# A change to a kernel

A Trainium2 kernel in Tile for eight cores. Each change is traced through the code before it is run; then its result is given, and at the end why.

## The inputs

From the reference program:

~~~python
kernel_name = 'mk_xattn_ffn_d1_seqx_r4_78718a'
~~~

The reference program's inputs, by name, type and shape, before any split over the cores:

~~~text
x: bfloat16 [4, 512, 512]
ctx_512: bfloat16 [4, 512, 128]
L0_xattn_W0: bfloat16 [8, 128, 64]
L0_xattn_a_self0: bfloat16 [8, 64]
L0_xattn_a_neigh0: bfloat16 [8, 64]
L0_xattn_b0: bfloat16 [8, 64]
L0_xattn_W1: bfloat16 [8, 512, 64]
L0_xattn_a_self1: bfloat16 [8, 64]
L0_xattn_a_neigh1: bfloat16 [8, 64]
L0_xattn_b1: bfloat16 [8, 64]
L0_ffn_gate_w: bfloat16 [64, 512]
L0_ffn_gate_up_proj: bfloat16 [64, 512, 384]
L0_ffn_down_proj: bfloat16 [64, 192, 512]
L0_ffn_shared_gate_w: bfloat16 [384, 512]
L0_ffn_shared_up_w: bfloat16 [384, 512]
L0_ffn_shared_down_w: bfloat16 [512, 384]
~~~

## The kernel

This version passes the check below.

~~~python
import ml_dtypes
import numpy as np
import concourse.bass as bass
import concourse.tile as tile
from concourse import mybir
from concourse.libnrt import PhysicalAddress, get_dma_mask_from_physical
from concourse.kernels.custom_comms.operand import DstId, remote_transfer
from concourse.kernels.custom_comms.mesh import (
    tile_mesh_reducescatter_device,
    tile_mesh_allgather_device,
)
from concourse.kernels.custom_comms.subchip_allgather import plan
BF, F32, U32 = mybir.dt.bfloat16, mybir.dt.float32, mybir.dt.uint32
ACT, ALU, AX = mybir.ActivationFunctionType, mybir.AluOpType, mybir.AxisListType
GROUPS = [list(range(8))]
P = 128
HI = 8 * 65
FT = HI + 8 * 64
XW = FT + 16
def input_shard_spec():
    all8 = ("core_a", "core_b", "hbm")
    ab = ("core_a", "core_b")
    return {
        "x": (ab, "hbm", None),
        "ctx_512": (ab, None, None),
        "L0_ffn_gate_up_proj": (all8, None, None),
        "L0_ffn_down_proj": (all8, None, None),
    }
def _consts():
    c = np.zeros((P, 8 + 1 + 128 + 1), np.float32)
    k = np.arange(P)
    e, ch = k // 16, k % 16
    c[:, 0:8] = e[:, None] == np.arange(8)[None, :]
    c[:, 8] = ch * 128 - 4096
    c[:, 9:137] = np.arange(128)[None, :]
    c[:, 137] = k
    b = np.zeros((P, 2, P), ml_dtypes.bfloat16)
    b[:, 0] = np.eye(P)
    b[:, 1] = (e[:, None] == e[None, :]) & (ch[:, None] < ch[None, :])
    s = np.zeros((P, 8, P), ml_dtypes.bfloat16)
    for h in range(8):
        s[h, h] = s[8 + h, h] = 1
    return c, b, s
def kernel(tc: tile.TileContext, ins: dict, outs: list) -> None:
    nc = tc.nc
    x, ctx = ins["x"], ins["ctx_512"]
    out = outs[0]
    W = {k[3:]: v for k, v in ins.items() if k.startswith("L0_")}
    xg = nc.dram_tensor("xg_all", [2048, 512], BF, kind="Internal")
    rt = nc.dram_tensor("rt_all", [8, 2048], F32, kind="Internal")
    partial = nc.dram_tensor("partial_sum", [2048 + P, 512], BF, kind="Internal")
    ctab, cbf, csel = (nc.inline_tensor(v, name=n) for v, n in zip(_consts(), ("ctab", "cbf", "csel")))
    with (
        tc.sbuf_pool(name="const", bufs=1) as cp,
        tc.sbuf_pool(name="work", bufs=2) as wp,
        tc.sbuf_pool(name="att", bufs=3) as ap_,
        tc.psum_pool(name="ps", bufs=1) as pp,
    ):
        half = nc.sync.partition_id() % 2
        own_off = nc.sync.snap(half * 256)
        par_off = nc.sync.snap(256 - half * 256)
        def psum(name, tag="mm", shape=(P, 512), dt=F32):
            bufs = {"mm": 1, "mg": 1}.get(tag, 2)
            return pp.tile(list(shape), dt, name=name, tag=tag, bufs=bufs)
        bc = {}
        w0 = cp.tile([P, 8, 64], BF, name="w0")
        nc.scalar.dma_start(out=w0[:], in_=W["xattn_W0"].rearrange("h f o -> f h o"))
        def load_bc(q, n):
            t = cp.tile([P, 512], BF, name="bc_" + n)
            q.dma_start(out=t[:], in_=W["xattn_" + n].rearrange("h o -> (h o)").partition_broadcast(P))
            bc[n] = t
        def load_row(q, n):
            t = cp.tile([1, 512], BF, name="row_" + n)
            q.dma_start(out=t[:], in_=W["xattn_" + n].rearrange("h o -> (h o)").unsqueeze(0))
            bc[n] = t
        cbt = cp.tile([P, 2, P], BF, name="cbt")
        idb, ltb = cbt[:, 0], cbt[:, 1]
        load_bc(nc.scalar, "a_neigh0")
        nc.gpsimd.dma_start(out=cbt[:], in_=cbf[:])
        load_bc(nc.scalar, "a_self0")
        ctxr = cp.tile([P, 2, 2, 128], BF, name="ctxr")
        nc.sync.dma_start(
            out=ctxr[:, 0], in_=ctx[0, bass.ds(own_off, 256), :].rearrange("(p j) f -> p j f", j=2))
        nc.sync.dma_start(
            out=ctxr[:, 1], in_=ctx[0, bass.ds(par_off, 256), :].rearrange("(p j) f -> p j f", j=2))
        xm = cp.tile([P, 2, 2, 256], BF, name="xm")
        xv = x[0].rearrange("(p j) f -> p j f", j=2)
        nc.sync.dma_start(out=xm[:, :, 0], in_=xv[:, :, bass.ds(own_off, 256)])
        nc.sync.dma_start(out=xm[:, :, 1], in_=xv[:, :, bass.ds(par_off, 256)])
        load_row(nc.sync, "b0")
        load_bc(nc.gpsimd, "a_neigh1")
        load_bc(nc.gpsimd, "a_self1")
        xc = cp.tile([P, 2, 512], BF, name="xc")
        nc.sync.dma_start(out=xc[:], in_=xv)
        w1 = cp.tile([P, 4, 8, 64], BF, name="w1")
        for c in range(4):
            nc.sync.dma_start(
                out=w1[:, c], in_=W["xattn_W1"][:, c * P:(c + 1) * P, :].rearrange("h p o -> p h o"))
        load_row(nc.sync, "b1")
        sel = cp.tile([P, 8, P], BF, name="sel")
        nc.sync.dma_start(out=sel[:], in_=csel[:])
        ct = cp.tile([P, 138], F32, name="ct")
        nc.sync.dma_start(out=ct[:], in_=ctab[:])
        gw = cp.tile([64, 512], BF, name="gw")
        nc.sync.dma_start(out=gw[:], in_=W["ffn_gate_w"][:, :])
        sgu = cp.tile([P, 2, 3, 512], BF, name="sgu")
        nc.sync.dma_start(out=sgu[:, 0], in_=W["ffn_shared_gate_w"].rearrange("(c p) f -> p c f", p=P))
        nc.sync.dma_start(out=sgu[:, 1], in_=W["ffn_shared_up_w"].rearrange("(c p) f -> p c f", p=P))
        sd = cp.tile([P, 4, 384], BF, name="sd")
        nc.sync.dma_start(out=sd[:], in_=W["ffn_shared_down_w"].rearrange("(c p) f -> p c f", p=P))
        zt = cp.tile([P, 512], BF, name="zt")
        nc.gpsimd.memset(zt[:], 0.0)
        nc.sync.dma_start(out=partial[:, :].rearrange("(p r) f -> p r f", p=P),
                          in_=zt[:].unsqueeze(1).to_broadcast([P, 17, 512]))
        wgu = cp.tile([P, 8, 4, 384], BF, name="wgu")
        wdn = cp.tile([96, 8, 2, 512], BF, name="wdn")
        for e in range(0, 8, 2):
            nc.sync.dma_start(
                out=wgu[:, e:e + 2],
                in_=W["ffn_gate_up_proj"][e:e + 2].rearrange("e (c p) f -> p e c f", p=P))
        for e in range(0, 8, 4):
            nc.sync.dma_start(
                out=wdn[:, e:e + 4],
                in_=W["ffn_down_proj"][e:e + 4].rearrange("e (c p) f -> p e c f", p=96))
        mhalf = cp.tile([P, 2], F32, name="mhalf")
        nc.gpsimd.memset(mhalf[:], -0.5)
        onesr = cp.tile([1, P], BF, name="onesr")
        nc.gpsimd.memset(onesr[:], 1.0)
        g1 = cp.tile([P, 2, P, 2], BF, name="g1")
        nc.gpsimd.memset(g1[:], 0.0)
        f0 = cp.tile([P, 4, FT], BF, name="f0", tag="f0gx")
        xo = cp.tile([P, 2, XW], BF, name="xo")
        xp = cp.tile([P, 2, XW], BF, name="xp")
        nc.gpsimd.memset(f0[:, :, 0:HI].rearrange("p c (h w) -> p c h w", h=8)[:, :, :, 64:65], 1.0)
        nc.gpsimd.memset(xo[:, :, 0:HI].rearrange("p c (h w) -> p c h w", h=8)[:, :, :, 64:65], 1.0)
        def rstd(out, var):
            ve = wp.tile([P, 1], F32, name="ve")
            nc.vector.tensor_scalar(out=ve[:], in0=var, scalar1=1e-5, scalar2=None, op0=ALU.add)
            nc.gpsimd.tensor_tensor(out=out, in0=ve[:], in1=mhalf[:, 0:1], op=ALU.pow)
        def transposes(dst, srcs, eng=None):
            pt = psum("pt", "pt", (P, 4, P), BF)
            m = srcs[0].shape[0]
            for i, s in enumerate(srcs):
                nc.tensor.transpose(pt[:, i, 0:m], s, idb[0:m, 0:m])
            src = pt[:, 0:len(srcs), 0:m]
            if len(dst.shape) == 4:
                src = src.rearrange("p (c q) m -> p c q m", c=dst.shape[1])
            (eng or nc.vector).tensor_copy(out=dst, in_=src)
        def wa_of(wa, wt, c, i, n, eng):
            tmp = wp.tile([P, 8, 64], F32, name="watmp")
            eng.tensor_tensor(out=tmp[:], in0=wt, in1=bc[n][:].rearrange("p (h o) -> p h o", h=8), op=ALU.mult)
            with nc.allow_low_precision("scores"):
                nc.vector.tensor_reduce(out=wa[:, c, i * 8:i * 8 + 8], in_=tmp[:], axis=AX.X, op=ALU.add)
        wa0 = cp.tile([P, 1, 16], BF, name="wa0")
        wa_of(wa0, w0[:], 0, 1, "a_neigh0", nc.vector)
        wa_of(wa0, w0[:], 0, 0, "a_self0", nc.vector)
        ctxT = cp.tile([P, 4, P], BF, name="ctxT")
        transposes(ctxT[:], [ctxr[:, c // 2, c % 2] for c in range(4)])
        ctxTn = ctxT[:].rearrange("f (a j) m -> f a m j", a=2)
        sn0 = cp.tile([P, 2, 8], F32, name="sn0")
        ps = psum("s0", "mm", (P, 128))
        for j in range(2):
            nc.tensor.matmul(ps[:, 8 * j:8 * j + 8], ctxT[:, j], wa0[:, 0, 0:8], start=True, stop=True)
        nc.vector.tensor_scalar(out=sn0[:].rearrange("p j h -> p (j h)"), in0=ps[:, 0:16], scalar1=-0.8,
                                scalar2=None, op0=ALU.mult)
        M = cp.tile([P, 2, 512], F32, name="M")
        M3 = cp.tile([P, 2, 3, 512], BF, name="M3")
        for j in range(2):
            xmj = xm[:, j].rearrange("p a m -> p (a m)")
            st = wp.tile([P, 6], F32, name="bnst")
            nc.vector.bn_stats(out=st[:], in_=xmj)
            mv = wp.tile([P, 2], F32, name="mv")
            nc.vector.bn_aggr(out=mv[:], in_=st[:])
            rs = wp.tile([P, 1], F32, name="rs")
            rstd(rs[:], mv[:, 1:2])
            nc.vector.tensor_scalar(out=M[:, j], in0=xmj, scalar1=mv[:, 0:1], scalar2=rs[:],
                                    op0=ALU.subtract, op1=ALU.mult)
            nc.vector.tensor_scalar(out=M[:, j], in0=M[:, j], scalar1=1.0, scalar2=1e10,
                                    op0=ALU.subtract, op1=ALU.mult)
        def split_M(j):
            t = wp.tile([P, 512], F32, name="mt")
            nc.scalar.copy(out=M3[:, j, 0], in_=M[:, j])
            nc.vector.tensor_tensor(out=t[:], in0=M[:, j], in1=M3[:, j, 0], op=ALU.subtract)
            nc.scalar.copy(out=M3[:, j, 1], in_=t[:])
            nc.vector.tensor_tensor(out=M3[:, j, 2], in0=t[:], in1=M3[:, j, 1], op=ALU.subtract)
        def split_feat(dst, mms, bias):
            ps = psum("feat")
            for i, (l, r) in enumerate(mms):
                nc.tensor.matmul(ps[:], l, r, start=(i == 0), stop=False)
            nc.tensor.matmul(ps[:], onesr[:], bias, start=False, stop=True)
            pv = ps[:].rearrange("p (h o) -> p h o", h=8)
            hi = dst[:, 0:HI].rearrange("p (h w) -> p h w", h=8)[:, :, 0:64]
            lo = dst[:, HI:FT].rearrange("p (h w) -> p h w", h=8)
            nc.scalar.copy(out=hi, in_=pv)
            nc.vector.tensor_tensor(out=lo, in0=pv, in1=hi, op=ALU.subtract)
        ON_POOL = (0, 2, 4, 6)
        G = cp.tile([P, 4, 512], F32, name="G", tag="big")
        def attention(g_mm, sn, feats, post, extra):
            tiles = [(j, h) for j in range(2) for h in range(8)]
            st, fill = {}, list(extra)
            def scores(t):
                j, h = tiles[t]
                if h in ON_POOL and j == 1:
                    src = G[:, ON_POOL.index(h)]
                else:
                    gb = psum("gb", "gb")
                    g_mm(gb, h, True)
                    src = gb[:]
                r = ap_.tile([P, 512], F32, name="r", bufs=4)
                nc.scalar.activation(out=r[:], in_=src, func=ACT.Relu, bias=sn[:, j, h:h + 1], scale=-0.8)
                st[t] = [r, src]
            def masks(t):
                j, h = tiles[t]
                if h in ON_POOL:
                    gh = G[:, ON_POOL.index(h)]
                    if j == 0:
                        nc.vector.tensor_copy(out=gh, in_=st[t][1])
                    mg = ap_.tile([P, 512], F32, name="mgs", bufs=2)
                    nc.gpsimd.tensor_tensor(out=mg[:], in0=M[:, j], in1=gh, op=ALU.add)
                else:
                    mg = psum("mg", "mg")
                    for k in range(3):
                        nc.tensor.matmul(mg[:], idb, M3[:, j, k], start=(k == 0), stop=False)
                    g_mm(mg, h, False)
                st[t][1] = mg
            def maxes(t):
                r, mg = st[t]
                ne = ap_.tile([P, 512], F32, name="ne", bufs=2)
                nm = ap_.tile([P, 1], F32, name="nm")
                nc.vector.tensor_tensor_reduce(out=ne[:], in0=r[:], in1=mg[:], scale=-1.0, scalar=3.0e38,
                                               op0=ALU.add, op1=ALU.min, accum_out=nm[:])
                st[t] = [ne, nm]
            def exps(t):
                ne, nm = st[t]
                pr = ap_.tile([P, 512], BF, name="pr", bufs=2)
                nc.scalar.activation(out=pr[:], in_=ne[:], func=ACT.Exp, bias=nm[:], scale=-1.0)
                st[t] = pr
            def turn(t):
                prv = st[t][:].rearrange("p (a m j) -> p a j m", a=2, j=2)
                prT = ap_.tile([P, 4, P], BF, name="prT")
                transposes(prT[:], [prv[:, c // 2, c % 2] for c in range(4)])
                st[t] = prT
            def values(t):
                j, h = tiles[t]
                if h % 4 == 0:
                    st["o"] = psum("o", "o", (P, 4, 65))
                o, prT = st["o"], st.pop(t)
                for c in range(4):
                    f = feats[c]
                    nc.tensor.matmul(o[:, h % 4, 0:65], prT[:, c], f[:, h * 65:h * 65 + 65],
                                     start=(c == 0), stop=False)
                    nc.tensor.matmul(o[:, h % 4, 0:64], prT[:, c], f[:, HI + h * 64:HI + h * 64 + 64],
                                     start=False, stop=(c == 3))
                if h % 4 == 3:
                    fill.append(finish(j, h // 4, o))
            def finish(j, hh, o):
                ri = wp.tile([P, 4, 1], F32, name="ri")
                nc.vector.reciprocal(out=ri[:], in_=o[:, :, 64:65])
                t = wp.tile([P, 4, 64], F32, name="elt")
                nc.vector.tensor_tensor(out=t[:], in0=o[:, :, 0:64], in1=ri[:].to_broadcast([P, 4, 64]),
                                        op=ALU.mult)
                yield
                ex = wp.tile([P, 4, 64], F32, name="elx")
                nc.scalar.activation(out=ex[:], in_=t[:], func=ACT.Exp)
                yield
                nc.vector.tensor_scalar(out=ex[:], in0=ex[:], scalar1=1.0, scalar2=1.0, op0=ALU.min,
                                        op1=ALU.subtract)
                hv = wp.tile([P, 256], F32, name="hv")
                nc.vector.scalar_tensor_tensor(
                    out=hv[:], in0=t[:].rearrange("p h o -> p (h o)"), scalar=0.0,
                    in1=ex[:].rearrange("p h o -> p (h o)"), op0=ALU.max, op1=ALU.add)
                fill.append(post(j, hh, hv))
            def work():
                for g in list(fill):
                    if next(g, fill) is fill:
                        fill.remove(g)
            n = len(tiles)
            with tc.manual_schedule():
                for step in range(n + 5):
                    for lag, stage in ((3, exps), (0, scores), (4, values), (2, maxes), (3, turn), (0, masks)):
                        if 0 <= step - lag < n:
                            stage(step - lag)
                    work()
                while fill:
                    work()
        def g_mm0(ps, h, first):
            nc.tensor.matmul(ps[:].rearrange("p (a m j) -> p a m j", a=2, j=2),
                             wa0[:, 0, 8 + h:9 + h].to_broadcast([P, P]), ctxTn, start=first, stop=True)
        for c in range(4):
            split_feat(f0[:, c], [(ctxT[:, c], w0[:].rearrange("p h o -> p (h o)"))], bc["b0"][:])
        split_M(0)
        split_M(1)
        wa1 = cp.tile([P, 4, 16], BF, name="wa1")
        hT = cp.tile([P, 4, 2, 2, P], BF, name="hT", tag="hlT")
        sn1 = cp.tile([P, 2, 8], F32, name="sn1")
        def scores_of_w1():
            for c in range(4):
                for i, n in enumerate(("a_self1", "a_neigh1")):
                    tmp = wp.tile([P, 8, 64], F32, name="watmp")
                    nc.gpsimd.tensor_tensor(out=tmp[:], in0=w1[:, c], op=ALU.mult,
                                            in1=bc[n][:].rearrange("p (h o) -> p h o", h=8))
                    yield
                    with nc.allow_low_precision("scores"):
                        nc.vector.tensor_reduce(out=wa1[:, c, i * 8:i * 8 + 8], in_=tmp[:], axis=AX.X, op=ALU.add)
        def split_T(dT, src, hl, j, hh):
            cols = slice(hh * 256, hh * 256 + 256)
            nc.scalar.copy(out=hl[:, 0, cols], in_=src)
            yield
            nc.vector.tensor_tensor(out=hl[:, 1, cols], in0=src, in1=hl[:, 0, cols], op=ALU.subtract)
            yield
            transposes(dT[:, 2 * hh:2 * hh + 2, :, j],
                       [hl[:, q, (2 * hh + c) * P:(2 * hh + c + 1) * P] for c in range(2) for q in range(2)])
            yield
        hls = {}
        def post0(j, hh, hv):
            if hh == 0:
                hls[j] = wp.tile([P, 2, 512], BF, name="hl")
            yield from split_T(hT, hv[:], hls[j], j, hh)
            if hh == 0:
                return
            pg = psum("pg", "mm", (P, 128))
            for c in range(4):
                nc.tensor.matmul(pg[:, 0:16], hT[:, c, 0, j], wa1[:, c], start=(c == 0), stop=(c == 3))
            nc.vector.tensor_scalar(out=sn1[:, j], in0=pg[:, 0:8], scalar1=-0.8, scalar2=None, op0=ALU.mult)
            nc.vector.tensor_copy(out=xo[:, j, FT:FT + 8], in_=pg[:, 8:16])
            nc.vector.tensor_tensor(out=xo[:, j, FT + 8:FT + 16], in0=pg[:, 8:16],
                                    in1=xo[:, j, FT:FT + 8], op=ALU.subtract)
            yield
            split_feat(xo[:, j, 0:FT],
                       [(hT[:, c, q, j], w1[:, c].rearrange("p h o -> p (h o)"))
                        for c in range(4) for q in range(2)], bc["b1"][:])
            yield
        attention(g_mm0, sn0, [f0[:, c] for c in range(4)], post0, [scores_of_w1()])
        gwT = cp.tile([P, 4, 64], BF, name="gwT")
        transposes(gwT[:], [gw[:, c * P:(c + 1) * P] for c in range(4)], nc.any)
        sguT = cp.tile([P, 2, 3, 4, P], BF, name="sguT")
        for g in range(2):
            for s in range(3):
                transposes(sguT[:, g, s], [sgu[:, g, s, c * P:(c + 1) * P] for c in range(4)], nc.any)
        sdT = cp.tile([P, 3, 4, P], BF, name="sdT")
        for s in range(3):
            transposes(sdT[:, s], [sd[:, c, s * P:(s + 1) * P] for c in range(4)], nc.any)
        with tc.collective(replica_groups=GROUPS, shared_outs=[xp[:]], sems=2) as cc:
            passed = cc.remote_sem_update_broadcast(cc.sems[1]).ins
            for arm in tc.SwitchCoreId([mybir.EngineType.Pool], n=128):
                mine = plan(2, 0)[arm.pa.phys]
                dst = [w.dst for w in mine.writes if w.dst != arm.pa.phys][0]
                pa = PhysicalAddress.from_phys(dst)
                cc.remote_dma_fused([remote_transfer(
                    dst_ids=[DstId(rid=pa.rid, pnc=pa.pnc)],
                    dma_engine_mask=get_dma_mask_from_physical(arm.pa.phys, dst),
                    remote_sem=cc.sems[0].sem, src=xo[:], dst=xp[:])])
            n_eng = bin(get_dma_mask_from_physical(0, [w.dst for w in plan(2, 0)[0].writes if w.dst != 0][0])).count("1")
            cc.wait_inc(cc.sems[0], n_eng, acquire=[xp[:]])
            cc.wait_inc(cc.sems[1], passed.remote_sem_inc(), acquire=[xp[:]])
        f1 = [xo[:, 0], xo[:, 1], xp[:, 0], xp[:, 1]]
        for a in range(2):
            pt = psum("pt", "pt", (P, 4, P), BF)
            for j in range(2):
                nc.tensor.transpose(pt[0:16, j], f1[2 * a + j][:, FT:FT + 16], idb)
            nc.vector.tensor_copy(out=g1[0:16, a].rearrange("k m j -> k j m"), in_=pt[0:16, 0:2])
        def g_mm1(ps, h, first):
            nc.tensor.matmul(ps[:], sel[:, h], g1[:].rearrange("k a m j -> k (a m j)"), start=first, stop=True)
        x2 = cp.tile([P, 2, 512], F32, name="x2")
        xnb = cp.tile([P, 2, 512], BF, name="xnb")
        xnT = cp.tile([P, 4, 2, 2, P], BF, name="xnT", tag="hlT")
        st1 = cp.tile([P, 2, 2, 6], F32, name="st1")
        vT = cp.tile([64, P, 2], F32, name="vT")
        def post1(j, hh, hv):
            cols = slice(hh * 256, hh * 256 + 256)
            nc.vector.tensor_tensor(out=x2[:, j, cols], in0=hv[:], in1=xc[:, j, cols], op=ALU.add)
            nc.vector.bn_stats(out=st1[:, j, hh], in_=x2[:, j, cols])
            yield
            if hh == 0:
                return
            mv = wp.tile([P, 2], F32, name="mv")
            nc.vector.bn_aggr(out=mv[:], in_=st1[:, j])
            rs = wp.tile([P, 1], F32, name="rs")
            rstd(rs[:], mv[:, 1:2])
            yield
            xn = wp.tile([P, 512], F32, name="xn", bufs=1)
            hl = wp.tile([P, 2, 512], BF, name="hl")
            for q in range(2):
                c2 = slice(q * 256, q * 256 + 256)
                nc.vector.tensor_scalar(out=xn[:, c2], in0=x2[:, j, c2], scalar1=mv[:, 0:1], scalar2=rs[:],
                                        op0=ALU.subtract, op1=ALU.mult)
                yield from split_T(xnT, xn[:, c2], hl, j, q)
            nc.gpsimd.tensor_copy(out=xnb[:, j], in_=hl[:, 0])
            ps = psum("logit", "mm", (P, 128))
            for c in range(4):
                for q in range(2):
                    nc.tensor.matmul(ps[:, 0:64], xnT[:, c, q, j], gwT[:, c],
                                     start=(c == 0 and q == 0), stop=(c == 3 and q == 1))
            yield
            nmx = wp.tile([P, 1], F32, name="nmx")
            nc.vector.tensor_reduce(out=nmx[:], in_=ps[:, 0:64], axis=AX.X, op=ALU.max, negate=True)
            sm = wp.tile([P, 1], F32, name="gsm")
            ex = wp.tile([P, 64], F32, name="gex")
            nc.scalar.activation(out=ex[:], in_=ps[:, 0:64], func=ACT.Exp, bias=nmx[:], scale=1.0,
                                 accum_out=sm[:])
            yield
            nc.vector.reciprocal(out=sm[:], in_=sm[:])
            nc.vector.tensor_scalar(out=ex[:], in0=ex[:], scalar1=sm[:], scalar2=None, op0=ALU.mult)
            t8 = wp.tile([P, 8], F32, name="t8")
            nc.vector.max(out=t8[:], in_=ex[:])
            gt = wp.tile([P, 64], F32, name="ggt")
            cnt = wp.tile([P, 1], F32, name="gcnt")
            nc.vector.tensor_scalar(out=gt[:], in0=ex[:], scalar1=t8[:, 5:6], scalar2=0.0, op0=ALU.is_gt,
                                    op1=ALU.add, accum_out=cnt[:])
            eq = wp.tile([P, 64], F32, name="geq")
            nc.vector.tensor_scalar(out=eq[:], in0=ex[:], scalar1=t8[:, 5:6], scalar2=None, op0=ALU.is_equal)
            pf = wp.tile([P, 64], F32, name="gpf")
            nc.vector.tensor_tensor_scan(out=pf[:], data0=eq[:], data1=eq[:], initial=cnt[:], op0=ALU.add,
                                         op1=ALU.bypass)
            nc.vector.scalar_tensor_tensor(out=eq[:], in0=pf[:], scalar=6.5, in1=eq[:], op0=ALU.is_lt, op1=ALU.mult)
            nc.vector.tensor_tensor(out=gt[:], in0=gt[:], in1=eq[:], op=ALU.add)
            val = wp.tile([P, 64], F32, name="gval")
            vb16 = wp.tile([P, 64], BF, name="gvb")
            nc.vector.scalar_tensor_tensor(out=val[:], in0=ex[:], scalar=1.0, in1=gt[:], op0=ALU.add,
                                           op1=ALU.mult)
            nc.vector.tensor_scalar(out=vb16[:], in0=val[:], scalar1=1.0, scalar2=None, op0=ALU.subtract)
            yield
            pt = psum("pt", "pt", (P, 4, P), BF)
            nc.tensor.transpose(pt[0:64, 0], vb16[:], idb)
            nc.vector.tensor_copy(out=vT[:, :, j], in_=pt[0:64, 0])
        attention(g_mm1, sn1, f1, post1, [])
        xg_v = xg[:, :].rearrange("(q j) f -> q (j f)", j=2)
        with tc.collective(replica_groups=GROUPS, shared_outs=[rt[:, :], xg[:, :]], sems=2) as cc:
            n0 = cc.remote_dma_broadcast_einops(
                rt[:, :], vT[:].rearrange("e p j -> e (p j)"), remote_sem=cc.sems[0],
                rearrange="R (S e) t -> S e (R t)")
            n1 = cc.remote_dma_broadcast_einops(
                xg_v, xnb[:].rearrange("p j f -> p (j f)"), remote_sem=cc.sems[1],
                repeat="R p f -> S (R p) f")
            cc.wait_inc(cc.sems[0], n0, acquire=[rt[:, :]])
            cc.wait_inc(cc.sems[1], n1, acquire=[xg[:, :]])
        hid = cp.tile([P, 3, 2, P], BF, name="shid")
        for s in range(3):
            ps = psum("mm2", "gb")
            for g in range(2):
                for c in range(4):
                    nc.tensor.matmul(ps[:, g * 256:(g + 1) * 256], sguT[:, g, s, c],
                                     xnT[:, c, 0].rearrange("p j m -> p (j m)"), start=(c == 0), stop=(c == 3))
            th = wp.tile([P, 256], F32, name="sth")
            nc.scalar.activation(out=th[:], in_=ps[:, 0:256], func=ACT.Tanh, scale=0.5)
            nc.vector.scalar_tensor_tensor(out=th[:], in0=th[:], scalar=1.0, in1=ps[:, 0:256], op0=ALU.add,
                                           op1=ALU.mult)
            nc.vector.tensor_tensor(out=hid[:, s].rearrange("p j m -> p (j m)"), in0=th[:], in1=ps[:, 256:512],
                                    op=ALU.mult)
        base = cp.tile([P, 2, 512], F32, name="base")
        for j in range(2):
            ps = psum("mm2", "gb")
            for s in range(3):
                nc.tensor.matmul(ps[:], hid[:, s, j], sdT[:, s].rearrange("p c m -> p (c m)"),
                                 start=(s == 0), stop=(s == 2))
            nc.vector.scalar_tensor_tensor(out=base[:, j], in0=ps[:], scalar=0.5, in1=x2[:, j], op0=ALU.mult,
                                           op1=ALU.add)
        va = cp.tile([P, P], F32, name="va")
        nc.sync.dma_start(out=va[:], in_=rt[:, :].rearrange("e (c t) -> (e c) t", t=P))
        mk = cp.tile([P, P], F32, name="mk")
        nc.vector.tensor_scalar(out=mk[:], in0=va[:], scalar1=0.0, scalar2=None, op0=ALU.is_ge)
        cs = cp.tile([P, P], F32, name="cs")
        nc.vector.tensor_tensor_scan(out=cs[:], data0=mk[:], data1=mk[:], initial=0.0, op0=ALU.add, op1=ALU.bypass)
        vb = cp.tile([P, P], BF, name="vb")
        nc.gpsimd.tensor_copy(out=vb[:], in_=va[:])
        tot = cp.tile([P, 1], BF, name="tot")
        nc.vector.tensor_copy(out=tot[:], in_=cs[:, 127:128])
        iota = ct[:, 9:137]
        ps = psum("mm2", "gb")
        nc.tensor.matmul(ps[:, 0:1], ltb, tot[:], start=True, stop=True)
        eb = cp.tile([P, 1], F32, name="eb")
        nc.vector.tensor_copy(out=eb[:], in_=ps[:, 0:1])
        en = cp.tile([P, 1], F32, name="en")
        nc.vector.tensor_tensor(out=en[:], in0=eb[:], in1=tot[:], op=ALU.add)
        csg = cp.tile([P, 129], BF, name="csg")
        nc.vector.tensor_scalar(out=csg[:, 0:128], in0=cs[:], scalar1=eb[:], scalar2=None, op0=ALU.add)
        nc.vector.tensor_copy(out=csg[:, 128:129], in_=ct[:, 8:9])
        oh = cp.tile([P, P], F32, name="oh")
        nc.vector.tensor_scalar(out=oh[:], in0=iota, scalar1=eb[:], scalar2=None, op0=ALU.is_ge)
        nc.vector.scalar_tensor_tensor(out=oh[:], in0=iota, scalar=en[:], in1=oh[:], op0=ALU.is_lt, op1=ALU.mult)
        ohe = cp.tile([P, 8, P], BF, name="ohe")
        for e in range(8):
            nc.vector.tensor_scalar(out=ohe[:, e], in0=oh[:], scalar1=ct[:, e:e + 1], scalar2=None,
                                    op0=ALU.mult)
        cnt = cp.tile([P, 8], F32, name="cnt")
        cof = cp.tile([P, 8], F32, name="cof")
        for e in range(8):
            ps = psum("mm2", "gb")
            nc.tensor.matmul(ps[:, 0:129], ohe[:, e], csg[:], start=True, stop=True)
            le = wp.tile([P, P], F32, name="le")
            nc.vector.tensor_scalar(out=le[:], in0=ps[:, 0:128], scalar1=ct[:, 137:138], scalar2=0.0,
                                    op0=ALU.is_le, op1=ALU.add, accum_out=cnt[:, e:e + 1])
            nc.vector.tensor_copy(out=cof[:, e:e + 1], in_=ps[:, 128:129])
        ix = cp.tile([P, 8], F32, name="ix")
        nc.vector.scalar_tensor_tensor(out=ix[:], in0=cnt[:], scalar=4096.0, in1=cof[:], op0=ALU.add, op1=ALU.add)
        ig = cp.tile([P, 8], U32, name="ig")
        nc.vector.tensor_scalar(out=ig[:], in0=ix[:], scalar1=2047.0, scalar2=None, op0=ALU.min)
        trash = cp.tile([P, 1], F32, name="trash")
        nc.vector.tensor_scalar(out=trash[:], in0=ct[:, 137:138], scalar1=2048.0, scalar2=None, op0=ALU.add)
        isc = cp.tile([P, 8], U32, name="isc")
        nc.vector.tensor_scalar(out=isc[:], in0=ix[:], scalar1=trash[:], scalar2=None, op0=ALU.min)
        wt = cp.tile([P, 8], F32, name="wt")
        for e in range(8):
            ps = psum("mm2", "gb")
            nc.tensor.matmul(ps[:, 0:128], ohe[:, e], vb[:], start=True, stop=True)
            wsel = wp.tile([P, P], F32, name="wsel")
            nc.vector.scalar_tensor_tensor(out=wsel[:], in0=iota, scalar=cnt[:, e:e + 1], in1=ps[:, 0:128],
                                           op0=ALU.is_equal, op1=ALU.mult, accum_out=wt[:, e:e + 1])
        nc.vector.tensor_scalar(out=wt[:], in0=wt[:], scalar1=0.5, scalar2=None, op0=ALU.mult)
        gx = cp.tile([P, 8, 512], BF, name="gx", tag="f0gx")
        for e in range(8):
            nc.gpsimd.indirect_dma_start(
                out=gx[:, e], out_offset=None, in_=xg[:, :],
                in_offset=bass.IndirectOffsetOnAxis(ap=ig[:, e:e + 1], axis=0))
        for e in range(8):
            gxT = wp.tile([P, 4, P], BF, name="gxT")
            transposes(gxT[:], [gx[:, e, c * P:(c + 1) * P] for c in range(4)], nc.any)
            ps = psum("gu", "gb", (96, 4, P))
            for i in range(4):
                for c in range(4):
                    nc.tensor.matmul(ps[:, i], wgu[:, e, c, i * 96:(i + 1) * 96], gxT[:, c],
                                     start=(c == 0), stop=(c == 3))
            th = wp.tile([96, 2, P], F32, name="eth")
            nc.scalar.activation(out=th[:], in_=ps[:, 0:2], func=ACT.Tanh, scale=0.5)
            nc.vector.scalar_tensor_tensor(out=th[:], in0=th[:], scalar=1.0, in1=ps[:, 0:2], op0=ALU.add,
                                           op1=ALU.mult)
            hd = wp.tile([96, 2, P], BF, name="ehd")
            nc.vector.tensor_tensor(out=hd[:], in0=th[:], in1=ps[:, 2:4], op=ALU.mult)
            po = psum("eo", "o")
            for i in range(2):
                nc.tensor.matmul(po[:], hd[:, i], wdn[:, e, i], start=(i == 0), stop=(i == 1))
            eo = wp.tile([P, 512], BF, name="eob", bufs=4)
            nc.scalar.activation(out=eo[:], in_=po[:], func=ACT.Copy, scale=wt[:, e:e + 1])
            nc.gpsimd.indirect_dma_start(
                out=partial[:, :], out_offset=bass.IndirectOffsetOnAxis(ap=isc[:, e:e + 1], axis=0),
                in_=eo[:], in_offset=None, compute_op=ALU.add)
        rsum = cp.tile([P, 1024], BF, name="rsum")
        tile_mesh_reducescatter_device(
            tc, rsum[:], partial[0:2048, :].rearrange("(q j) f -> q (j f)", j=2), "R (S p) f -> S p f",
            replica_groups=GROUPS)
        fin = cp.tile([P, 1024], BF, name="fin")
        nc.vector.tensor_tensor(out=fin[:], in0=rsum[:], in1=base[:].rearrange("p j f -> p (j f)"), op=ALU.add)
        fall = cp.tile([P, 8, 1024], BF, name="fall", tag="big")
        tile_mesh_allgather_device(tc, fall[:], fin[:], "R p f -> S p R f", replica_groups=GROUPS)
        nc.sync.dma_start(
            out=out.rearrange("b (h p j) f -> p (b h) (j f)", h=2, j=2), in_=fall[:])
~~~

## The check

Each version is built for the chip and then run in the instruction-level simulator with its race detector on. The run must end, and the outputs must be finite and agree with the reference within bounds. A version can fail by a data race, a semaphore race, a deadlock, NaN or inf, wrong values, a read of memory that it has not written, or a refusal by the build. The simulator fills memory that was never written with NaN and refuses most reads of bytes that still belong to an earlier tile. Tile gives a tile its slot at its first write; tiles of one tag take their slots in the order in which the code first writes them, while other ready work may be reordered; a deadlock over slots is found when the kernel is built. The race detector takes semaphore waits and drains, with what follows from them, as order. Queue order serves between TensorE's matmuls and transposes, except in the row-tile case below; on another engine it does not order a compute instruction's write after an earlier compute instruction's read, whatever the distance. It also counts as data races, when nothing orders them, two engines on one PSUM bank and 32-partition quadrant, reads included; two matmuls from different row tiles of one tiling mode into one bank and quadrant; and two Pool instructions in which different Q7 cores both read or both write the same 16 partitions, the cores being counted from each operand's start partition. A wait on an engine's compute instruction covers its earlier compute instructions. Most reads of SBUF or PSUM bytes last written under another tensor's name are refused, padding included.

## Change 1, to the kernel above

~~~diff
--- before.py
+++ after.py
@@ -109,7 +109,7 @@
         sd = cp.tile([P, 4, 384], BF, name="sd")
         nc.sync.dma_start(out=sd[:], in_=W["ffn_shared_down_w"].rearrange("(c p) f -> p c f", p=P))
         zt = cp.tile([P, 512], BF, name="zt")
-        nc.gpsimd.memset(zt[:], 0.0)
+        nc.vector.memset(zt[:], 0.0)
         nc.sync.dma_start(out=partial[:, :].rearrange("(p r) f -> p r f", p=P),
                           in_=zt[:].unsqueeze(1).to_broadcast([P, 17, 512]))
         wgu = cp.tile([P, 8, 4, 384], BF, name="wgu")
@@ -145,15 +145,19 @@
             src = pt[:, 0:len(srcs), 0:m]
             if len(dst.shape) == 4:
                 src = src.rearrange("p (c q) m -> p c q m", c=dst.shape[1])
-            (eng or nc.vector).tensor_copy(out=dst, in_=src)
+            (nc.scalar.copy if eng is nc.scalar else (eng or nc.vector).tensor_copy)(out=dst, in_=src)
+        warm = cp.tile([P, 1], F32, name="warm")
+        nc.scalar.activation(out=warm[:], in_=mhalf[:, 0:1], func=ACT.Exp)
         def wa_of(wa, wt, c, i, n, eng):
-            tmp = wp.tile([P, 8, 64], F32, name="watmp")
+            tmp = wp.tile([P, 8, 64], BF, name="watmp")
             eng.tensor_tensor(out=tmp[:], in0=wt, in1=bc[n][:].rearrange("p (h o) -> p h o", h=8), op=ALU.mult)
+            yield
             with nc.allow_low_precision("scores"):
                 nc.vector.tensor_reduce(out=wa[:, c, i * 8:i * 8 + 8], in_=tmp[:], axis=AX.X, op=ALU.add)
         wa0 = cp.tile([P, 1, 16], BF, name="wa0")
-        wa_of(wa0, w0[:], 0, 1, "a_neigh0", nc.vector)
-        wa_of(wa0, w0[:], 0, 0, "a_self0", nc.vector)
+        for _ in wa_of(wa0, w0[:], 0, 0, "a_self0", nc.gpsimd):
+            for _ in wa_of(wa0, w0[:], 0, 1, "a_neigh0", nc.vector):
+                pass
         ctxT = cp.tile([P, 4, P], BF, name="ctxT")
         transposes(ctxT[:], [ctxr[:, c // 2, c % 2] for c in range(4)])
         ctxTn = ctxT[:].rearrange("f (a j) m -> f a m j", a=2)
@@ -165,7 +169,7 @@
                                 scalar2=None, op0=ALU.mult)
         M = cp.tile([P, 2, 512], F32, name="M")
         M3 = cp.tile([P, 2, 3, 512], BF, name="M3")
-        for j in range(2):
+        def mask_term(j):
             xmj = xm[:, j].rearrange("p a m -> p (a m)")
             st = wp.tile([P, 6], F32, name="bnst")
             nc.vector.bn_stats(out=st[:], in_=xmj)
@@ -173,35 +177,43 @@
             nc.vector.bn_aggr(out=mv[:], in_=st[:])
             rs = wp.tile([P, 1], F32, name="rs")
             rstd(rs[:], mv[:, 1:2])
+            yield
             nc.vector.tensor_scalar(out=M[:, j], in0=xmj, scalar1=mv[:, 0:1], scalar2=rs[:],
                                     op0=ALU.subtract, op1=ALU.mult)
             nc.vector.tensor_scalar(out=M[:, j], in0=M[:, j], scalar1=1.0, scalar2=1e10,
                                     op0=ALU.subtract, op1=ALU.mult)
-        def split_M(j):
-            t = wp.tile([P, 512], F32, name="mt")
+            yield
+        def mask_parts(j):
+            t = wp.tile([P, 512], F32, name="mt", bufs=1)
             nc.scalar.copy(out=M3[:, j, 0], in_=M[:, j])
-            nc.vector.tensor_tensor(out=t[:], in0=M[:, j], in1=M3[:, j, 0], op=ALU.subtract)
+            nc.gpsimd.tensor_tensor(out=t[:], in0=M[:, j], in1=M3[:, j, 0], op=ALU.subtract)
+            yield
             nc.scalar.copy(out=M3[:, j, 1], in_=t[:])
-            nc.vector.tensor_tensor(out=M3[:, j, 2], in0=t[:], in1=M3[:, j, 1], op=ALU.subtract)
-        def split_feat(dst, mms, bias):
-            ps = psum("feat")
+            nc.gpsimd.tensor_tensor(out=M3[:, j, 2], in0=t[:], in1=M3[:, j, 1], op=ALU.subtract)
+            yield
+        for _ in mask_term(0):
+            pass
+        def feat_psum(ps, mms, first, bias=None):
             for i, (l, r) in enumerate(mms):
-                nc.tensor.matmul(ps[:], l, r, start=(i == 0), stop=False)
-            nc.tensor.matmul(ps[:], onesr[:], bias, start=False, stop=True)
+                nc.tensor.matmul(ps[:], l, r, start=(first and i == 0), stop=False)
+            if bias is not None:
+                nc.tensor.matmul(ps[:], onesr[:], bias, start=False, stop=True)
+        def split_feat(dst, ps):
             pv = ps[:].rearrange("p (h o) -> p h o", h=8)
             hi = dst[:, 0:HI].rearrange("p (h w) -> p h w", h=8)[:, :, 0:64]
             lo = dst[:, HI:FT].rearrange("p (h w) -> p h w", h=8)
             nc.scalar.copy(out=hi, in_=pv)
             nc.vector.tensor_tensor(out=lo, in0=pv, in1=hi, op=ALU.subtract)
-        ON_POOL = (0, 2, 4, 6)
+        ON_POOL = {(j, h): h // 2 for j in range(2) for h in (0, 2, 4, 6)}
+        ON_POOL[0, 1] = 3
         G = cp.tile([P, 4, 512], F32, name="G", tag="big")
-        def attention(g_mm, sn, feats, post, extra):
+        def attention(g_mm, sn, feats, post, extra, closing=()):
             tiles = [(j, h) for j in range(2) for h in range(8)]
-            st, fill = {}, list(extra)
+            st, fill = {}, [g for at, g in extra if at == 0]
             def scores(t):
                 j, h = tiles[t]
-                if h in ON_POOL and j == 1:
-                    src = G[:, ON_POOL.index(h)]
+                if j == 1 and (j, h) in ON_POOL:
+                    src = G[:, ON_POOL[j, h]]
                 else:
                     gb = psum("gb", "gb")
                     g_mm(gb, h, True)
@@ -211,8 +223,8 @@
                 st[t] = [r, src]
             def masks(t):
                 j, h = tiles[t]
-                if h in ON_POOL:
-                    gh = G[:, ON_POOL.index(h)]
+                if (j, h) in ON_POOL:
+                    gh = G[:, ON_POOL[j, h]]
                     if j == 0:
                         nc.vector.tensor_copy(out=gh, in_=st[t][1])
                     mg = ap_.tile([P, 512], F32, name="mgs", bufs=2)
@@ -281,31 +293,35 @@
                         if 0 <= step - lag < n:
                             stage(step - lag)
                     work()
+                    fill.extend(g for at, g in extra if at == step + 1)
                 while fill:
                     work()
+                for g in closing:
+                    for _ in g:
+                        pass
         def g_mm0(ps, h, first):
             nc.tensor.matmul(ps[:].rearrange("p (a m j) -> p a m j", a=2, j=2),
                              wa0[:, 0, 8 + h:9 + h].to_broadcast([P, P]), ctxTn, start=first, stop=True)
-        for c in range(4):
-            split_feat(f0[:, c], [(ctxT[:, c], w0[:].rearrange("p h o -> p (h o)"))], bc["b0"][:])
-        split_M(0)
-        split_M(1)
+        def feats0():
+            for c in range(4):
+                ps = psum("feat")
+                feat_psum(ps, [(ctxT[:, c], w0[:].rearrange("p h o -> p (h o)"))], True, bc["b0"][:])
+                split_feat(f0[:, c], ps)
+                yield
         wa1 = cp.tile([P, 4, 16], BF, name="wa1")
         hT = cp.tile([P, 4, 2, 2, P], BF, name="hT", tag="hlT")
         sn1 = cp.tile([P, 2, 8], F32, name="sn1")
         def scores_of_w1():
             for c in range(4):
                 for i, n in enumerate(("a_self1", "a_neigh1")):
-                    tmp = wp.tile([P, 8, 64], F32, name="watmp")
-                    nc.gpsimd.tensor_tensor(out=tmp[:], in0=w1[:, c], op=ALU.mult,
-                                            in1=bc[n][:].rearrange("p (h o) -> p h o", h=8))
-                    yield
-                    with nc.allow_low_precision("scores"):
-                        nc.vector.tensor_reduce(out=wa1[:, c, i * 8:i * 8 + 8], in_=tmp[:], axis=AX.X, op=ALU.add)
+                    yield from wa_of(wa1, w1[:, c], c, i, n, nc.gpsimd)
         def split_T(dT, src, hl, j, hh):
             cols = slice(hh * 256, hh * 256 + 256)
-            nc.scalar.copy(out=hl[:, 0, cols], in_=src)
-            yield
+            if j == 1 and hh == 1:
+                nc.vector.tensor_copy(out=hl[:, 0, cols], in_=src)
+            else:
+                nc.scalar.copy(out=hl[:, 0, cols], in_=src)
+                yield
             nc.vector.tensor_tensor(out=hl[:, 1, cols], in0=src, in1=hl[:, 0, cols], op=ALU.subtract)
             yield
             transposes(dT[:, 2 * hh:2 * hh + 2, :, j],
@@ -316,30 +332,37 @@
             if hh == 0:
                 hls[j] = wp.tile([P, 2, 512], BF, name="hl")
             yield from split_T(hT, hv[:], hls[j], j, hh)
+            mms = [(hT[:, c, q, j], w1[:, c].rearrange("p h o -> p (h o)"))
+                   for c in (2 * hh, 2 * hh + 1) for q in range(2)]
             if hh == 0:
+                hls[j, "ps"] = psum("feat")
+                feat_psum(hls[j, "ps"], mms, True)
                 return
-            pg = psum("pg", "mm", (P, 128))
+            pg = psum("pg", "pt", (P, 128))
             for c in range(4):
                 nc.tensor.matmul(pg[:, 0:16], hT[:, c, 0, j], wa1[:, c], start=(c == 0), stop=(c == 3))
+            feat_psum(hls[j, "ps"], mms, False, bc["b1"][:])
             nc.vector.tensor_scalar(out=sn1[:, j], in0=pg[:, 0:8], scalar1=-0.8, scalar2=None, op0=ALU.mult)
             nc.vector.tensor_copy(out=xo[:, j, FT:FT + 8], in_=pg[:, 8:16])
             nc.vector.tensor_tensor(out=xo[:, j, FT + 8:FT + 16], in0=pg[:, 8:16],
                                     in1=xo[:, j, FT:FT + 8], op=ALU.subtract)
             yield
-            split_feat(xo[:, j, 0:FT],
-                       [(hT[:, c, q, j], w1[:, c].rearrange("p h o -> p (h o)"))
-                        for c in range(4) for q in range(2)], bc["b1"][:])
-            yield
-        attention(g_mm0, sn0, [f0[:, c] for c in range(4)], post0, [scores_of_w1()])
+            split_feat(xo[:, j, 0:FT], hls[j, "ps"])
+            yield
         gwT = cp.tile([P, 4, 64], BF, name="gwT")
-        transposes(gwT[:], [gw[:, c * P:(c + 1) * P] for c in range(4)], nc.any)
         sguT = cp.tile([P, 2, 3, 4, P], BF, name="sguT")
-        for g in range(2):
-            for s in range(3):
-                transposes(sguT[:, g, s], [sgu[:, g, s, c * P:(c + 1) * P] for c in range(4)], nc.any)
         sdT = cp.tile([P, 3, 4, P], BF, name="sdT")
-        for s in range(3):
-            transposes(sdT[:, s], [sd[:, c, s * P:(s + 1) * P] for c in range(4)], nc.any)
+        def turn_weights(which):
+            for i, (dst, src) in enumerate(which):
+                transposes(dst, [src(c) for c in range(4)], nc.scalar if i % 2 else nc.vector)
+                yield
+        gate_T = [(gwT[:], lambda c: gw[:, c * P:(c + 1) * P])]
+        gu_T = [(sguT[:, g, s], lambda c, g=g, s=s: sgu[:, g, s, c * P:(c + 1) * P])
+                for g in range(2) for s in range(3)]
+        down_T = [(sdT[:, s], lambda c, s=s: sd[:, c, s * P:(s + 1) * P]) for s in range(3)]
+        attention(g_mm0, sn0, [f0[:, c] for c in range(4)], post0,
+                  [(0, feats0()), (0, mask_parts(0)), (2, mask_term(1)), (4, mask_parts(1)), (4, scores_of_w1())],
+                  [turn_weights(gate_T + gu_T)])
         with tc.collective(replica_groups=GROUPS, shared_outs=[xp[:]], sems=2) as cc:
             passed = cc.remote_sem_update_broadcast(cc.sems[1]).ins
             for arm in tc.SwitchCoreId([mybir.EngineType.Pool], n=128):
@@ -423,7 +446,7 @@
             pt = psum("pt", "pt", (P, 4, P), BF)
             nc.tensor.transpose(pt[0:64, 0], vb16[:], idb)
             nc.vector.tensor_copy(out=vT[:, :, j], in_=pt[0:64, 0])
-        attention(g_mm1, sn1, f1, post1, [])
+        attention(g_mm1, sn1, f1, post1, [(4, turn_weights(down_T))])
         xg_v = xg[:, :].rearrange("(q j) f -> q (j f)", j=2)
         with tc.collective(replica_groups=GROUPS, shared_outs=[rt[:, :], xg[:, :]], sems=2) as cc:
             n0 = cc.remote_dma_broadcast_einops(
~~~

### Trace

1. Hunks in order.
- `zt` memset moves from Pool to DVE.
- `transposes` gains a ScalarE copy branch. `warm` [P,1] F32 is new, and ACT Exp reads `mhalf` into it.
- `wa_of` becomes a generator, `watmp` goes F32 to BF, and the `a_self0` product moves to Pool.
- The `M` loop becomes `mask_term(j)`. `split_M` becomes `mask_parts(j)`, with its subtractions on Pool and `mt` at bufs=1.
- `split_feat` is divided into `feat_psum` and `split_feat`. `ON_POOL` becomes a dict with the extra entry `(0,1): 3`.
- `attention` takes timed `extra` and `closing`. `feats0` becomes a filler.
- `split_T` uses DVE for j=1, hh=1. `post0` opens the "mm" bank at hh=0 and finishes it at hh=1; `pg` moves to tag "pt".
- Weight transposes go to `closing` of the first attention and to fillers of the second.

2. `zt` and `warm`. `nc.vector.memset(zt[:], 0.0)` precedes the DMA that reads `zt`, under the same name. `mhalf` is written by `nc.gpsimd.memset(mhalf[:], -0.5)` above `warm`, so nothing unwritten is read. exp(-0.5) is finite, and `warm` has no reader.

3. `wa_of` at the head. The outer loop issues the Pool product for `a_self0`, runs the neighbour generator whole, then resumes for the self reduce. Two `watmp` tiles are live against bufs=2. Columns 0:8 and 8:16 of `wa0` are both written before `ps[...]` is computed from `wa0[:, 0, 0:8]`. The reduce stays inside `allow_low_precision`, and that context does not span a yield. Both Pool operands start at partition 0, so each Q7 core keeps its own partitions.

4. Does rounding the products to bf16 spoil values? `M` is (xnorm-1)*1e10. Each row's largest of 512 entries is expected well above 1 after normalising, so M there is of order 1e10, where an fp32 step is about 1000 or more. Scores of ordinary size vanish in `M + g` and in `r + mg`. The softmax is therefore decided by M, and equal M values stay equal. The coarser `wa0` and `wa1` do not move the choice.

5. `mask_parts`. t = M - hi and then t - mid are exact fp32 differences, and the remainder fits bf16, so Pool gives the same parts as DVE. Operands are SBUF F32 and BF; nothing touches PSUM, which Pool cannot reach. `mt` with one buffer: part 0 uses it in steps 0 and 1, part 1 in steps 4 and 5, so no later tile is needed before the earlier is released.

6. When are the mask pieces first read? `mask_parts(0)` starts in `work()` of step 0 and finishes `M3[:,0,2]` in step 1. Tiles (0,0), (0,1), (0,2) are all in `ON_POOL`, so the first PE mask is (0,3) at step 3, after the write. Without `ON_POOL[0, 1] = 3`, step 1 would read `M3` before its parts were complete. For j=1, `mask_term(1)` joins at the end of step 1, computes statistics in step 2 and `M[:,1]` in step 3; `mask_parts(1)` joins at the end of step 3 and runs in steps 4 and 5. The first j=1 mask is step 8.

7. `G` slot 3 is shared: (0,1) writes it at step 1 and (0,6) at step 6. Could j=1 read the wrong one? `(1,1)` is not a key, so it takes `gb` and PE; (1,6) maps to 3, last written by (0,6). That matches. Three consecutive `mgs` tiles against bufs=2: in step 2 the stage order is maxes (lag 2) before masks, so `mgs` of tile 0 has its reader issued before tile 2 takes the slot.

8. `feats0` against `values`. Fillers of steps 0, 1, 2, 3 write `f0[:,0]` to `f0[:,3]`. `values(0)` is at step 4 and reads all four; the last writer is issued just before. The 64th columns hold the 1.0 memset.

9. Bank "mm" has one buffer and is now held across `post0` halves. j=0, hh=0: values end at step 7, finish uses works 7, 8, 9, post runs 10, 11, 12, and `psum("feat")` opens at 13. j=0, hh=1: values 11, finish 11 to 13, post 14 to 16, the remaining matmuls at 17, `split_feat` at 18. j=1, hh=0: values 15, finish 15 to 17, post from 18, `psum("feat")` at 21. So the second tile follows the first's readers. Other "mm" users: `feats0` ended at step 3, `s0` lies earlier, `logit` comes only in the second attention, and `pg` is now "pt". No cycle over the slot arises.

10. j=1, hh=1: values 19, finish 19, 20, 21, post at 22 with the DVE copy and no yield, transposes at 23, matmuls at 24. The hh=0 half opened its group at 21. `hls[1]` was set at 18. First and second halves use c = 0,1 and 2,3, so every c is counted once.

11. Accumulation over the pause. Only i=0 of hh=0 has start=True, and the hh=1 call passes `first` False. The Trainium skill's PSUM page says a `first_mm` matmul clears only its own bank; `pg` and the transposes start groups in "pt" banks, so the open partial sum keeps its bits. The bias matmul closes with stop=True, and `split_feat` reads one `yield` later.

12. `pg` in "pt": 128 fp32 is 512 B, inside one bank. Its matmuls and DVE readers are all in one filler call, so it holds one of two slots briefly. Banks total mm 1 + mg 1 + pt 2 + gb 2 + o 2 = 8, unchanged.

13. `wa1`: the filler joins at step 4, issues eight products in steps 4 to 11 and the last reduce in 12. The first `wa1` reader is step 17.

14. Weight transposes. `closing` runs within the first manual block and writes `gwT` and `sguT` before `post1` and `hid`. `down_T` runs in steps 4 to 6 of the second attention, before `base` reads `sdT`. Lambdas bind g and s as defaults. `gw` chunks have m=64, matching `gwT` [P,4,64]. ScalarE may read bf16 from PSUM and writes SBUF here. Whether `eng is nc.scalar` holds depends on `nc.scalar` being one object; that definition is not printed, so it is left open.

15. `split_T` in `post1`: for j=1, q=1 only one yield is dropped; write, subtract and transposes keep their order. SBUF: `watmp` and `mt` shrink and `warm` is tiny.

16. Weighing. No printed line gives an early read, a slot cycle or a changed value. The riskiest new access is the "mm" bank held from step 13 to 18; it closes because the next tenant opens at step 21 and `pg` was moved to "pt". The remaining doubt is builder detail, namely the engine identity test and mixed-dtype Pool subtraction. The forecast is a pass.

Verdict before the run: it passes the check (chance of passing: 82 in 100).

### Result

The version passed the check.

## Why change 1 passed

A near version read memory that it had not written, or went out of bounds:

~~~text
concourse.bass_interp.WorkerFailure: Worker process crashed during simulation: 1 (exit code 1), 2 (exit code 1), 3 (exit code 1), 4 (exit code 1), 5 (exit code 1), 7 (exit code 1), 8 (exit code 1)
Worker 1 raised RuntimeError: Attempt to read data for sbuf tensor M3_192 (id: 39) accessed memory that's uninitialized
(The other workers' errors are in this exception's `raised`, and on stderr.)
~~~

From that version to this one:

~~~diff
--- before.py
+++ after.py
@@ -187,9 +187,7 @@
             t = wp.tile([P, 512], F32, name="mt", bufs=1)
             nc.scalar.copy(out=M3[:, j, 0], in_=M[:, j])
-            yield
             nc.gpsimd.tensor_tensor(out=t[:], in0=M[:, j], in1=M3[:, j, 0], op=ALU.subtract)
             yield
             nc.scalar.copy(out=M3[:, j, 1], in_=t[:])
-            yield
             nc.gpsimd.tensor_tensor(out=M3[:, j, 2], in0=t[:], in1=M3[:, j, 1], op=ALU.subtract)
             yield
~~~

The place that decides is the third mask part of the first row group, `M3[:, 0, 2]`. Its first reader is the PE mask of tile (0,3): `for k in range(3)` with `M3[:, j, k]`. Tiles (0,0), (0,1) and (0,2) are in `ON_POOL`, so that read falls in step 3. In a step every stage is issued before `work()`, so a filler's write must come in the work of step 2 or earlier.

In this version `mask_parts` has two yields. It joins at 0, makes part 0 and `t` in the work of step 0, and parts 1 and 2 in the work of step 1, one step inside the limit.

The near version had four yields: part 0 in work 0, `t` in work 1, part 1 in work 2 and part 2 in work 3. The matmul on `M3[:, 0, 2]` in step 3 was then written before its producer. The message names `M3_192` as uninitialized; it does not give the part, so part 2 is likely, by this count. Row group 1 was safe even there: works 4 to 7, first PE mask in step 9.

The deciding rule, that an ordinary matmul's read of SBUF bytes not yet written is refused, comes from the check and the message; the positions come from the code.

On a chip. No chip run of this version is shown, and a pass in the simulator leaves that open.

The trace in hindsight. Step 6 decided it: it counted the parts of row group 0 complete in step 1 and the first PE read at step 3, which is the margin that the near version overran by one step. Steps 9 and 10 recount correctly: the "mm" bank is held from 13 to 18 and opened again at 21. Step 15 is false in "only one yield is dropped": for j=1, q=1 the high-part copy also moves from `nc.scalar.copy` to `nc.vector.tensor_copy`; the order of its reads and writes is as the step says. Step 4 rested on expected input values, and step 14 left open whether `eng is nc.scalar` holds. The pass shows that the bounds were met with the bf16 products and that the Pool subtractions were accepted.

To carry over. When straight-line setup becomes a filler generator in a hand-ordered schedule, count its yields and check that the work call writing each part comes before the step whose stage first reads it.
